# A change to a kernel

A Trainium2 kernel in raw Bass. Each change is traced through the code before it is run; then its result is given, and at the end why.

## The inputs

The reference program's inputs, by name, type and shape:

~~~text
x: float32 [32, 64, 256]
ctx_512: float32 [32, 64, 64]
L0_attn_q_w: float32 [256, 256]
L0_attn_q_b: float32 [256]
L0_attn_k_w: float32 [256, 256]
L0_attn_k_b: float32 [256]
L0_attn_v_w: float32 [256, 256]
L0_attn_v_b: float32 [256]
L0_attn_o_w: float32 [256, 256]
L0_attn_o_b: float32 [256]
L0_xattn_q_norm_w: float32 [256]
L0_xattn_k_norm_w: float32 [64]
L0_xattn_w_out: float32 [256, 256]
L0_ffn_Wq: float32 [256, 256]
L0_ffn_Wk: float32 [256, 256]
L0_ffn_Wv: float32 [256, 256]
L0_ffn_Wo: float32 [256, 256]
L0_ffn_w_ln1: float32 [256]
L0_ffn_w_ln2: float32 [256]
L0_ffn_Wr: float32 [8, 256]
L0_ffn_Wg: float32 [8, 512, 256]
L0_ffn_Wu: float32 [8, 512, 256]
L0_ffn_Wd: float32 [8, 256, 512]
L1_attn_w_qkv: float32 [384, 256]
L1_attn_b_qkv: float32 [384]
L1_attn_w_out: float32 [256, 256]
L1_attn_b_out: float32 [256]
L1_xattn_Wq: float32 [2048, 256]
L1_xattn_w_kc_q: float32 [16, 128, 192]
L1_xattn_w_kc_kv: float32 [16, 128, 64]
L1_xattn_W_qr: float32 [16, 192, 64]
L1_xattn_W_kr: float32 [16, 64, 64]
L1_xattn_Wo: float32 [256, 2048]
L1_ffn_weight_up: float32 [1024, 256]
L1_ffn_weight_down: float32 [256, 1024]
L1_ffn_norm_weight: float32 [256]
L1_ffn_gamma: float32 [256]
~~~

## The kernel

This version passes the check below. Parts that the changes do not touch are left out, as marked.

~~~python
from collections import namedtuple
from contextlib import ExitStack
import numpy as np
import concourse.bass as bass
from concourse import mybir
ALU = mybir.AluOpType
ACT = mybir.ActivationFunctionType
AX = mybir.AxisListType
F32 = mybir.dt.float32
BF16 = mybir.dt.bfloat16
F32R = mybir.dt.float32r
U32 = mybir.dt.uint32
# ... lines 13 to 15 left out
PAIRS = B // 2
# ... lines 17 to 42 left out
FFN = [("up", KC * HID), ("down", HID // P * D)]
EXPERT = [("gate", KC * I), ("up", KC * I), ("down", I // P * D)]
# ... lines 45 to 78 left out
def pipelined(eng, groups, per, stages, margin=2):
    deepest = max(lag for _, lag in stages)
    first = min(groups, -(-(deepest + margin) // per))
    for unit in range(first * per):
        for stage, lag in stages:
            if unit >= lag:
                stage((unit - lag) // per, (unit - lag) % per)
    if first < groups:
        with eng.Fori(first, groups) as i:
            for u in range(per):
                for stage, lag in stages:
                    stage(i + (u - lag) // per, (u - lag) % per)
    for unit in range(groups * per, groups * per + deepest):
        for stage, lag in stages:
            if unit - lag < groups * per:
                stage((unit - lag) // per, (unit - lag) % per)
# ... lines 95 to 102 left out
def decoder(nc, dram, out):
    with ExitStack() as ctx:
# ... lines 105 to 134 left out
        T, SM = part(tables, TABLES), part(small, SMALL)
# ... lines 136 to 154 left out
        ld = sems("ld", "x0 xt0 early0 x xt ctx tables causal small early l1a latent ffn expert0 expert1")
# ... lines 156 to 158 left out
        def stat_cols(slot, j, n=1):
            return stat[:, slot * 64 + j:slot * 64 + j + n]
        def dve_add_residual(L, i, slot, unit, pair, acc, out_ready, acc_times=1):
# ... lines 162 to 167 left out
            nc.vector.tensor_tensor(xn[:, slot], acc, X[:, pair, :], ALU.add).then_inc(L.s.y.sem, 1)
        def dve_norm_stats(L, unit, slot):
# ... lines 170 to 175 left out
            nc.vector.tensor_scalar(stat_cols(slot, 10), stat_cols(slot, 9), LN_EPS, None, ALU.add).then_inc(L.s.eps.sem, 1)
# ... lines 177 to 179 left out
        def dve_norm(L, unit, slot):
            wait_done(nc.vector, L.s.rstd, unit)
            nc.vector.tensor_scalar(xn[:, slot], xn[:, slot], stat_cols(slot, 8), stat_cols(slot, 11),
                                    ALU.subtract, ALU.mult).then_inc(L.s.xn.sem, 1)
        def pool_store_x(L, unit, slot, pair):
            wait_done(nc.gpsimd, L.s.xn if L.norm else L.s.y, unit)
            if L.twice:
                nc.gpsimd.tensor_tensor(X[:, pair, :], X[:, pair, :], xn[:, slot], ALU.add).then_inc(L.s.x_stored.sem, 1)
            else:
                nc.gpsimd.tensor_copy(X[:, pair, :], xn[:, slot]).then_inc(L.s.x_stored.sem, 1)
        def act_square(L, unit, slot):
            wait_done(nc.scalar, L.s.xn if L.norm else L.s.y, unit)
            wait_freed(nc.scalar, L.s.xtr if L.transposes else L.s.xo, unit, 2)
            nc.scalar.activation(xo[:, slot], xn[:, slot], ACT.Square, accum_out=stat_cols(slot, 12)).then_inc(L.s.ss.sem, 1)
        def dve_mean_square(L, unit, slot):
            wait_done(nc.vector, L.s.ss, unit)
            nc.vector.tensor_scalar(stat_cols(slot, 13), stat_cols(slot, 12), 1.0 / D, L.rms, ALU.mult,
                                    ALU.add).then_inc(L.s.ms.sem, 1)
        def pool_rms(L, unit, slot):
            wait_done(nc.gpsimd, L.s.ms, unit)
            nc.gpsimd.tensor_tensor(stat_cols(slot, 14), stat_cols(slot, 13), T.negsq, ALU.pow).then_inc(L.s.rr.sem, 1)
# ... lines 201 to 205 left out
            wait_freed(nc.tensor, L.s.xe, unit, 1)
            if L.v_ahead is not None:
                nc.tensor.wait_ge(L.s.vbd.sem, L.s.vbd.base + least(unit + 1 + L.v_ahead, PAIRS))
            if L.router:
                wait_freed(nc.tensor, L.s.lg, unit, 1)
            src = xo if L.rms else xn
            for kc in range(KC):
                mm = nc.tensor.transpose(ps[:, 5, kc * P:(kc + 1) * P], src[:, slot, kc * P:(kc + 1) * P], T.ident)
            mm.then_inc(L.s.xtr.sem, 1)
        def act_copy_xt(L, unit, slot):
            wait_done(nc.scalar, L.s.xtr, unit)
            if L.router:
                wait_freed(nc.scalar, L.s.xt_stored, unit, 2)
                wait_freed(nc.scalar, L.s.routed, unit, 2)
            for kc in range(KC):
                scale = L.xt_scale[:, kc:kc + 1] if L.xt_scale is not None else 1.0
                dst = xe[:, slot, kc, :] if L.router else XT[:, kc, bass.ds(unit * P, P)]
                a = nc.scalar.activation(dst, ps[:, 5, kc * P:(kc + 1) * P], ACT.Copy, scale=scale)
            a.then_inc(L.s.xe.sem, 1)
        def pool_store_xt(L, unit, slot, pair):
            wait_done(nc.gpsimd, L.s.xe, unit)
            high = x_parts[:, 0, :, bass.ds(pair * P, P)]
            nc.gpsimd.tensor_copy(high, xe[:, slot]).then_inc(L.s.x_high.sem, 1)
            wait_done(nc.gpsimd, L.s.x_high, unit)
            nc.gpsimd.tensor_tensor(x_parts[:, 1, :, bass.ds(pair * P, P)], xe[:, slot], high.bitcast(F32),
                                    ALU.subtract).then_inc(L.s.xt_stored.sem, 1)
        def wait_sublayer(eng, L):
            eng.wait_ge(L.s.x_stored.sem, L.s.x_stored.base + PAIRS)
            if L.router:
                wait_done(eng, L.s.lg, PAIRS - 1)
            if L.transposes:
                wait_done(eng, L.s.xt_stored if L.router else L.s.xe, PAIRS - 1)
            elif L.rms:
                wait_done(eng, L.s.xo, PAIRS - 1)
        lin = named(bias_x=True, norm=True, rms=1e-5, transposes=False, router=False, xt_scale=None, twice=False,
                              s=sems("lin", POST + " ready xts q_psum kv_psum qb kb vb low ex qk kvz kvz_masked att "
                                     "den rden an atr anT o xb vones"))
        qk = wk.kbd[:, 0:1024].rearrange("p (b n) -> p b n", b=2)
        qk_exp = wk.pT.rearrange("p (b n) -> p b n", b=2)
        v_one = wk.sd[:, 0:544].rearrange("p (b h n) -> p b h n", b=2, h=2)
        kvz = wk.sd[:, 544:1632].rearrange("p (b q n) -> p b q n", b=2, q=4)
        an = wk.qT.rearrange("p (b n) -> p b n", b=2)
        lin_rec = scores_inv
        def lin_pool():
            s = lin.s
            pool = nc.gpsimd
            pool.memset(v_one[:, :, :, 128:136], 1.0).then_inc(s.vones.sem, 1)
            cross_keys_pool()
            pool.wait_ge(ld.xt0.sem, ld.xt0.base + 16)
            pool.wait_ge(ld.x0.sem, ld.x0.base + 16)
            pool.wait_ge(ld.small.sem, ld.small.base + 16)
            pool.wait_ge(ld.tables.sem, ld.tables.base + 16)
            def load(i, k):
                u = 2 * i + k
                if isinstance(u, int) and u == FIRST:
                    pool.wait_ge(ld.xt.sem, ld.xt.base + 16)
                    pool.wait_ge(ld.x.sem, ld.x.base + 16)
                wait_freed(pool, s.kv_psum, u, 2)
                pool.tensor_copy(xts[:, k], XT[:, :, bass.ds(u * P, P)]).then_inc(s.xts.sem, 1)
# ... lines 265 to 273 stand in the diff
            pe.wait_ge(ld.early0.sem, ld.early0.base + 16)
            pe.wait_ge(ld.tables.sem, ld.tables.base + 16)
            def project(i, k):
                u = 2 * i + k
                wait_done(pe, s.xts, u)
                wait_freed(pe, s.qb, u, 2)
                for m in range(2):
                    for kc in range(KC):
                        mm = pe.matmul(ps[:, 2 + k, m * P:(m + 1) * P], early.l0_q[:, kc * D + m * P:kc * D + (m + 1) * P],
                                       xts[:, k, kc], start=kc == 0, stop=kc == 1)
                mm.then_inc(s.q_psum.sem, 1)
                wait_freed(pe, s.kb, u, 2)
                wait_freed(pe, s.vb, u, 2)
                for kc in range(KC):
                    mm = pe.matmul(ps[:, k, :], xts[:, k, kc], early.l0_kv[:, kc * 512:(kc + 1) * 512],
                                   start=kc == 0, stop=kc == 1)
                mm.then_inc(s.kv_psum.sem, 1)
            def sums(i, k):
                u = 2 * i + k
                wait_done(pe, s.qk, u)
                wait_done(pe, s.vb, u)
                pe.wait_ge(s.vones.sem, s.vones.base + 1)
                wait_freed(pe, s.kvz_masked, u, 1)
                for b in range(2):
                    for h in range(2):
                        r = slice(64 * b, 64 * b + 64)
                        mm = pe.matmul(ps[:, 4 + b, h * 136:(h + 1) * 136], qk[r, k, 256 + h * P:256 + (h + 1) * P],
                                       v_one[r, k, h, :], start=True, stop=True)
                mm.then_inc(s.kvz.sem, 1)
            def attend(i, k):
                u = 2 * i + k
                wait_done(pe, s.kvz_masked, u)
                wait_freed(pe, s.an, u, 1)
                for b in range(2):
                    for h in range(2):
                        mm = pe.matmul(ps[64 * b:64 * b + 64, 6, h * 136:(h + 1) * 136],
                                       qk[:, k, h * P + 64 * b:h * P + 64 * b + 64], kvz[:, k, 2 * b + h, :],
                                       start=True, stop=True)
                mm.then_inc(s.att.sem, 1)
            def turn(i, k):
                u = 2 * i + k
                wait_done(pe, s.an, u)
                wait_freed(pe, s.y, u, 1)
                for h in range(2):
                    mm = pe.transpose(ps[:, 7, 256 + h * P:256 + (h + 1) * P], an[:, k, h * P:(h + 1) * P], T.ident)
                mm.then_inc(s.atr.sem, 1)
            def project_out(i, k):
                u = 2 * i + k
                wait_done(pe, s.anT, u)
                wait_freed(pe, s.y, u, 1)
                for h in range(2):
                    mm = pe.matmul(ps[:, 7, 0:D], avT[:, k, h], early.l0_o[:, h * D:(h + 1) * D], start=h == 0, stop=h == 1)
                mm.then_inc(s.o.sem, 1)
            pipelined(pe, PAIRS // 2, 2, [(attend, 2), (project, 0), (sums, 1), (project_out, 3), (turn, 2)])
        def lin_act():
            s = lin.s
            act = nc.scalar
            act.wait_ge(ld.small.sem, ld.small.base + 16)
            act.wait_ge(ld.tables.sem, ld.tables.base + 16)
            act.activation(ident_bf[:, :], T.ident, ACT.Copy).then_inc(setup.ident.sem, 1)
            def bias_q(i, k):
                u = 2 * i + k
                wait_done(act, s.q_psum, u)
                wait_freed(act, s.att, u, 2)
                for m in range(2):
                    a = act.activation(qk[:, k, m * P:(m + 1) * P], ps[:, 2 + k, m * P:(m + 1) * P], ACT.Identity,
                                       bias=SM.l0_qb[:, m:m + 1])
                a.then_inc(s.qb.sem, 1)
            def exponent(i, k):
                u = 2 * i + k
                wait_done(act, s.low, u)
                act.activation(qk_exp[:, k], qk_exp[:, k], ACT.Exp).then_inc(s.ex.sem, 1)
            def copy_att(i, k):
                u = 2 * i + k
                wait_done(act, s.atr, u)
# ... lines 349 to 355 stand in the diff
            dve.wait_ge(ld.small.sem, ld.small.base + 16)
            dve.wait_ge(ld.tables.sem, ld.tables.base + 16)
            def bias_kv(i, k):
                u = 2 * i + k
                wait_done(dve, s.kv_psum, u)
                wait_freed(dve, s.kvz, u, 2)
                dve.tensor_tensor(qk[:, k, 256:512], ps[:, k, 0:256], SM.l0_kvb[:, 0:256], ALU.add).then_inc(s.kb.sem, 1)
                dve.tensor_tensor(v_one[:, k, :, 0:P], ps[:, k, 256:512].rearrange("p (h n) -> p h n", h=2),
                                  SM.l0_kvb[:, 256:512].rearrange("p (h n) -> p h n", h=2), ALU.add).then_inc(s.vb.sem, 1)
            def low(i, k):
                u = 2 * i + k
                wait_done(dve, s.qb, u)
                wait_done(dve, s.kb, u)
                wait_freed(dve, s.qk, u, 2)
                dve.tensor_scalar(qk_exp[:, k], qk[:, k], 0.0, None, ALU.min).then_inc(s.low.sem, 1)
            def elu(i, k):
                u = 2 * i + k
                wait_done(dve, s.ex, u)
                dve.scalar_tensor_tensor(out=qk[:, k], in0=qk[:, k], scalar=0.0, in1=qk_exp[:, k], op0=ALU.max,
                                         op1=ALU.add).then_inc(s.qk.sem, 1)
            def keep_heads(i, k):
                u = 2 * i + k
                wait_done(dve, s.kvz, u)
                wait_freed(dve, s.att, u, 2)
                mask = T.kvz_mask[:, None, :].broadcast_to([P, 2, 136])
                for b in range(2):
                    ins = dve.tensor_tensor(kvz[:, k, 2 * b:2 * b + 2, :], ps[:, 4 + b, 0:272].rearrange("p (h n) -> p h n", h=2),
                                            mask, ALU.mult)
                ins.then_inc(s.kvz_masked.sem, 1)
            def divide(i, k):
                u = 2 * i + k
                wait_done(dve, s.att, u)
                both = ps[:, 6, 0:272].rearrange("p (h n) -> p h n", h=2)
                den = scores_sum[:, k, :]
                dve.tensor_scalar(den.rearrange("p (h n) -> p h n", h=2), both[:, :, 128:136], 1e-6, None,
                                  ALU.add).then_inc(s.den.sem, 1)
                wait_done(dve, s.den, u)
                dve.reciprocal(lin_rec[:, k, :], den).then_inc(s.rden.sem, 1)
                wait_done(dve, s.rden, u)
                wait_freed(dve, s.atr, u, 2)
                for h in range(2):
                    rec = lin_rec[:, k, 8 * h:8 * h + 8, None].broadcast_to([P, 8, 16])
                    ins = dve.tensor_tensor(an[:, k, h * P:(h + 1) * P].rearrange("p (n e) -> p n e", n=8),
                                            both[:, h, 0:P].rearrange("p (n e) -> p n e", n=8), rec, ALU.mult)
                ins.then_inc(s.an.sem, 1)
            def post1(i, k):
                u = 2 * i + k
                dve_add_residual(lin, i, k, u, u, ps[:, 7, 0:D], s.o)
                dve_norm_stats(lin, u, k)
            def post3(i, k):
                u = 2 * i + k
                wait_freed(dve, lin.s.xo, u, 1)
                dve_mean_square(lin, u, k)
            def post4(i, k):
                u = 2 * i + k
                wait_done(dve, s.rr, u)
# ... lines 412 to 419 stand in the diff
        soft_sems = signals_of("soft", SOFT + " " + POST)
        counted = {n: 0 for n in (SOFT + " " + POST).split()}
        def soft(kind, drop, **k):
            signals = {}
            for n in counted:
                if n in drop.split():
                    continue
                signals[n] = Signal(soft_sems[n].sem, counted[n])
                times = k.get("upp", 1) if n in UNIT_STEPS else 1
                times *= {"rope": 3, "av": 2 if kind == "latent" else 1}.get(n, 1)
                counted[n] += 1 if n == "zero" else PAIRS * times
            if kind == "self0":
                signals["y"] = Signal(soft_sems["own_y"].sem)
            project = 1 if kind == "cross" else 0
            n = project + (1 if kind == "latent" else 2)
            turn_x = n + 5 if k.get("rms") else n + 4
            lags = named(project=project, scores=n, values_in=n + 1, turn=n + 2, out=n + 3, turn_x=turn_x, route=turn_x + 1)
            return named(**{**dict(lags=lags, kind=kind, upp=1, bias_x=False, norm=True, rms=None, transposes=True, router=False,
                                   xt_scale=None, v_ahead=3, masked=False, twice=False, s=named(**signals)), **k})
        QUANT = "xw amax gam inv_gam q1 q2 part down own_y"
        def only(names):
            return " ".join(n for n in counted if n not in names.split())
        cross = soft("cross", QUANT + " xt_stored x_high xts qk_psum v_psum xb avT1 routed lg", scale=0.25, rms=1e-5, xt_scale=SM.ln1, masked=True, v_ahead=None)
        causal_self = soft("self0", QUANT + " y rope qk_t xq kst xb avT1 stats aggr eps rstd xn", scale=0.25, norm=False, rms=1e-5,
                           xt_scale=SM.ln2, router=True, masked=True, twice=True)
        grouped = soft("self1", QUANT + " xt_stored x_high rope qk_t xq kst avT1 ss ms rr xo routed lg", scale=8.0 ** -0.5, bias_x=True, upp=2, v_ahead=1)
        latent = soft("latent", "x_high rope xq xts kbd qk_psum v_psum xb ss ms rr xo routed lg xtr xe xt_stored " + QUANT, scale=1.0,
                      v_ahead=None, transposes=False)
        ffn = soft("ffn", only("ss ms rr xw amax gam inv_gam q1 q2 xo xtr xe scored exped pt0 pt1 ptc0 ptc1 part down o y stats aggr "
                               "eps rstd xn x_stored"), transposes=False)
        qry = named(**signals_of("qry", "q mult add t out"), high=Signal(lin.s.ex.sem, PAIRS), low=Signal(lin.s.qk.sem, PAIRS),
                    sent=[Signal(ld.x0.sem, 16), Signal(ld.xt0.sem, 16)],
                    back=[Signal(ld.expert0.sem, 16 * E // 2), Signal(ld.expert1.sem, 16 * E // 2)])
        xq = wk.xts.rearrange("p (b n) -> p b n", b=2)
        kst = kT[:, :, 1, :]
        k_rope = mid[:, 0:1024].rearrange("p (t n) -> p t n", t=PAIRS)
        rope_w = mid[:, 1024:1536].rearrange("p (b n) -> p b n", b=2)
        k_tmp = mid[:, 1536:4608].rearrange("p (b t n) -> p b t n", b=3, t=PAIRS)
        qts = wk.kbd.rearrange("p (b h t) -> p b h t", b=2, h=8)
        fold_o = big[:, 4096:6144].rearrange("p (n c) -> p n c", n=8)
        cT = work[:, 0:1024].rearrange("p (n t) -> p n t", n=8)
        logits = sbuf("logits", [P, PAIRS, E])
        def at(L, i, k):
            return 2 * L.upp * i + k, k % 2, 2 * i + k // L.upp, k // L.upp, k % L.upp
        def run(eng, L, stages):
            pipelined(eng, PAIRS // 2, 2 * L.upp, stages, margin=2 * L.upp)
        def soft_pe(L):
            s, pe = L.s, nc.tensor
            def project(i, k):
                u, us, p, slot, a = at(L, i, k)
                if a:
                    return
                if L.kind in ("cross", "latent"):
                    if L.kind == "cross":
                        wait_done(pe, s.xq, p)
                        wait_freed(pe, s.q, p, 1)
                    wait_done(pe, s.kst, p)
                    wait_freed(pe, s.k, p, 1)
                    if L.kind == "cross":
# ... lines 479 to 535 left out
            def turn(i, k):
# ... lines 537 to 598 left out
            def turn_x(i, k):
# ... lines 600 to 610 left out
            stages = [(turn, g.turn), (scores, g.scores)] + ([(route, g.route)] if L.router else []) + [(project_out, g.out)]
            stages += ([(turn_x, g.turn_x)] if L.transposes else []) + [(project, g.project)]
            run(pe, L, stages + ([(project_values, g.values_in)] if L.kind in ("self0", "self1") else []) + [(values, g.turn)])
        def soft_act(L):
# ... lines 615 to 667 left out
            def exponent(i, k):
# ... lines 669 to 671 left out
            def square(i, k):
                u, us, p, slot, a = at(L, i, k)
                act_square(L, p, slot)
# ... lines 675 to 699 left out
            stages = [(copy_pt, g.turn)] + ([(copy_logits, g.route)] if L.router else []) + ([(square, g.out + 1)] if L.rms else [])
            stages += [(copy_xt, g.turn_x)] if L.transposes else []
            stages += [(exponent, g.scores), (copy_qkv, g.project)]
            stages += [(copy_av, g.turn), (spread_v, g.values_in)]
            run(act, L, stages)
        def soft_dve(L):
# ... lines 706 to 718 left out
            def inverse_sum(i, k):
                u, us, p, slot, a = at(L, i, k)
                wait_done(dve, s.exped, u)
                dve.tensor_reduce(scores_sum[:, us], sd[:, us].rearrange("p (n t) -> p n t", t=64), AX.X,
                                  ALU.add).then_inc(s.summed.sem, 1)
# ... lines 724 to 731 left out
            def spread_v(i, k):
# ... lines 733 to 738 left out
                for b in range(2):
                    rb = slice(64 * b, 64 * b + 64)
                    for x in range(2):
# ... lines 742 to 745 left out
                        ins = dve.tensor_tensor(dst, src, bias, ALU.add)
# ... lines 747 to 753 left out
            def add(p, slot):
# ... lines 755 to 758 left out
            stages = [(copy_pt, g.turn)] + ([(post(lambda p, slot: dve_scale_rms(L, p, slot)), g.out + 2)] if L.rms else [])
            if L.rms:
                stages += [(post(lambda p, slot: dve_mean_square(L, p, slot)), g.out + 1)]
            stages += [(top, g.scores), (below_top, g.scores), (post(add), g.out), (inverse_sum, g.scores)]
            if L.norm:
                stages += [(post(lambda p, slot: dve_norm(L, p, slot)), g.out)]
# ... lines 765 to 767 left out
        def soft_pool(L):
            s, pool = L.s, nc.gpsimd
            pool.memset(wk.vbd, 0.0).then_inc(s.zero.sem, 1)
            def load(i, k):
# ... lines 772 to 774 left out
                if L.kind in ("cross", "latent"):
# ... lines 776 to 791 left out
                    for m in range(2):
                        ins = pool.tensor_tensor(xq[:, slot, m * P:(m + 1) * P].rearrange("p (c g d) -> p c g d", c=2, g=4),
                                                 by_tile(xr)[:, m], by_tile(part2)[:, m], ALU.add)
# ... lines 795 to 798 left out
                if L.bias_x:
                    pool.tensor_tensor(X[:, p, :], X[:, p, :], SM.l1_ob, ALU.add).then_inc(s.xb.sem, 1)
# ... lines 801 to 813 left out
            def divide(i, k):
# ... lines 815 to 826 left out
            if L.rms:
                stages += [(post(lambda p, slot: pool_rms(L, p, slot)), g.out + 1)]
            if L.norm:
                stages += [(post(lambda p, slot: pool_rstd(L, p, slot)), g.out)]
            stages += [(divide, g.scores), (post(lambda p, slot: pool_store_x(L, p, slot, p)), g.out), (spread_k, g.project)]
            if L.router:
                stages += [(post(lambda p, slot: pool_store_xt(L, p, slot, p)), g.turn_x)]
            run(pool, L, stages)
        def cross_keys_dve():
# ... lines 836 to 847 left out
            step(dve.tensor_reduce(ss, sq, AX.X, ALU.add))
            dve.tensor_scalar(ss, ss, 1.0 / DC, 1e-5, ALU.mult, ALU.add).then_inc(s.key_ms.sem, 1)
# ... lines 850 to 858 left out
            dve.tensor_tensor(k_rope, sq, part2, ALU.add).then_inc(s.keys.sem, 1)
# ... lines 860 to 870 left out
        moe = sems("moe", "top idx gap ex one p1 p2 idxf hot hot1 hot2 cw cwe gu silu h h_high h_low w_high w_low down acc")
# ... lines 872 to 886 left out
        def route_dve():
# ... lines 888 to 897 left out
            dve.tensor_scalar(share[:, 1], share[:, 0], 1.0, None, ALU.add).then_inc(moe.one.sem, 1)
# ... lines 899 to 913 left out
            dve.tensor_tensor(cw[:, :, :].rearrange("p e t -> p t e"), hot[:, 0], hot[:, 1], ALU.add).then_inc(moe.cw.sem, 1)
# ... lines 915 to 919 left out
        def moe_pe():
            pe = nc.tensor
            def gate_up(i, k):
# ... lines 923 to 925 left out
                for m in range(MT):
                    j = MT * u + m
                    wait_freed(pe, moe.h, j, 2)
                    for n, name in enumerate(("gate", "up")):
                        for y, (a, b) in enumerate(PRODUCTS):
                            w = (expert[slot][a].gate, expert[slot][a].up)[n]
# ... lines 932 to 935 left out
            def down(i, k):
                u, us, e, slot, c = moe_place(i, k)
                for t in range(4):
                    j = 4 * u + t
                    wait_freed(pe, moe.acc, j, 4)
                    for m in range(MT):
                        if t == 0:
                            pe.wait_ge(moe.h_low.sem, MT * u + m + 1)
                        for y, (a, b) in enumerate(PRODUCTS):
                            mm = pe.matmul(ps[:, 4 + t, 0:D], hidden[:, us, a, m, t * P:(t + 1) * P],
                                           expert[slot][b].down[:, m * D:(m + 1) * D], start=m + y == 0, stop=m + y == MT + 1)
                    mm.then_inc(moe.down.sem, 1)
            pipelined(pe, E // 2, 2 * CHUNKS, [(gate_up, 0), (down, 1)])
        def moe_act():
            act = nc.scalar
            def gate(i, k):
                u, us, e, slot, c = moe_place(i, k)
                for m in range(MT + 1):
# ... lines 954 to 958 left out
                    if m == 0:
                        wait_freed(act, moe.down, u, 2, 4)
# ... lines 961 to 963 left out
            pipelined(act, E // 2, 2 * CHUNKS, [(gate, 0)])
        def moe_dve():
            dve = nc.vector
            def gated(i, k):
                u, us, e, slot, c = moe_place(i, k)
                wait_freed(dve, moe.down, u, 2, 4)
# ... lines 970 to 978 left out
            def accumulate(i, k):
# ... lines 980 to 982 left out
                for t in range(4):
                    wait_done(dve, moe.down, 4 * u + t)
# ... lines 985 to 987 left out
                    dve.scalar_tensor_tensor(out=X[:, q], in0=ps[:, 4 + t, 0:D], scalar=cwe[:, slot, q:q + 1], in1=X[:, q],
                                             op0=ALU.mult, op1=ALU.add).then_inc(moe.acc.sem, 1)
            pipelined(dve, E // 2, 2 * CHUNKS, [(gated, 0), (accumulate, 1)])
# ... lines 991 to 1013 left out
        norm = named(stats=Signal(moe.top.sem, PAIRS), aggr=Signal(moe.idx.sem, PAIRS), eps=Signal(moe.gap.sem, 1),
                     rstd=Signal(moe.ex.sem, 1), x=Signal(lin.s.an.sem, PAIRS), xtr=Signal(lin.s.atr.sem, PAIRS),
                     xe=Signal(lin.s.anT.sem, PAIRS))
# ... lines 1017 to 1019 left out
        def norm_dve():
# ... lines 1021 to 1027 left out
            dve.tensor_scalar(norm_rstd, norm_moments[:, :, 1], LN_EPS, None, ALU.add).then_inc(norm.eps.sem, 1)
# ... lines 1029 to 1048 left out
        fold = named(**signals_of("fold", "psum act dve kv"), low=Signal(lin.s.low.sem, PAIRS),
                     x_high=Signal(lin.s.kb.sem, PAIRS), x_low=Signal(lin.s.vb.sem, PAIRS))
# ... lines 1051 to 1100 left out
        def fold_copies_dve():
# ... lines 1102 to 1115 left out
            for at0 in range(8):
                dve.wait_ge(fold.act.sem, H1 + 8 + at0 + 1)
                dve.tensor_tensor(fold_s[1][:, at0 // 2, at0 % 2], fold_s_full[:, at0 // 2, at0 % 2],
                                  fold_s[0][:, at0 // 2, at0 % 2].bitcast(F32), ALU.subtract).then_inc(fold.low.sem, 1)
# ... lines 1120 to 1129 left out
        def rotate_kv_dve():
# ... lines 1131 to 1139 left out
            dve.tensor_tensor(ctx_tok[:, :, :], t1, t2, ALU.add).then_inc(fold.kv.sem, 1)
# ... lines 1141 to 1145 left out
        def query_pe():
# ... lines 1147 to 1161 left out
            def to_keys(i, k):
                u = 4 * i + k
                wait_freed(pe, qry.out, u, 1, 2)
                for pair in range(2):
                    pe.wait_ge(qry.low.sem, qry.low.base + 3 * u + 2 + pair)
# ... lines 1167 to 1172 left out
            pipelined(pe, TOK // GT, 4, [(make, 0), (to_keys, 1)])
# ... lines 1174 to 1176 left out
        def query_dve():
            dve = nc.vector
            def low(u, t, b):
                wait_rotated_freed(dve, u, t)
                wait_done(dve, qry.high, 3 * u + t)
                dve.tensor_tensor(rotated[:, 1, t], turned[:, b, 0::2], rotated[:, 0, t].bitcast(F32), ALU.subtract).then_inc(qry.low.sem, 1)
            def mult(i, k):
                u = 4 * i + k
                for t in range(3):
# ... lines 1186 to 1188 left out
                    wait_freed(dve, qry.low, j, 2)
# ... lines 1190 to 1194 left out
                    if t:
                        low(u, t - 1, 1 - b)
                    elif not (isinstance(u, int) and u < 1):
                        low(u - 1, 2, 1 - b)
            pipelined(dve, TOK // GT, 4, [(mult, 0)])
            low(4 * (TOK // GT) - 1, 2, (3 * 3 + 2) % 2)
        def query_pool():
            pool = nc.gpsimd
            def combine(i, k):
                u = 4 * i + k
                for t in range(3):
# ... lines 1206 to 1209 left out
                    pool.tensor_tensor(turned[:, b, 2], turned[:, b, 2], turned[:, b, 3], ALU.add).then_inc(qry.add.sem, 1)
            pipelined(pool, TOK // GT, 4, [(combine, 0)])
        def query_act():
            act = nc.scalar
            def high(i, k):
                u = 4 * i + k
                for t in range(3):
                    b = (3 * k + t) % 2
                    wait_rotated_freed(act, u, t)
                    wait_done(act, qry.add, 3 * u + t)
# ... lines 1220 to 1226 left out
            pipelined(act, TOK // GT, 4, [(copy, 1), (high, 0)])
        def query_sync():
            sp = nc.sync
            for u in range(4 * (TOK // GT)):
                for pair in range(2):
                    sp.wait_ge(qry.out.sem, 2 * u + pair + 1)
                    at0 = u // 4 * GT
                    sp.dma_start(q_lat[:, 2 * (u % 4) + pair, at0:at0 + GT], outgoing[:, pair]).then_inc(qry.sent[pair].sem, 16)
            sp.dma_start(mid[:, 0:4096], dram["ffn"]).then_inc(ld.ffn.sem, 16)
            for n in range(2):
                wait_done(sp, qry.sent[n], 4 * (TOK // GT) - 1, 16)
            for p in range(PAIRS):
                wait_freed(sp, latent.s.scored, p, 2)
                sp.dma_start(qts[:, p % 2], q_lat[:, :, p * P:(p + 1) * P]).then_inc(qry.back[p % 2].sem, 16)
        tern = sems("tern", "sums total mean inv scaled rounded up down gs")
        fw = part(mid, FFN)
        up_q = XT[:, 0, 0:KC * HID // 2].bitcast(BF16)
        tst = sbuf("tst", [P, 8])
        xq_t = sbuf("xq_t", [P, 2, KC, P], BF16)
        gs = small[:, pieces(SMALL)[0]["f_gamma"][0]:pieces(SMALL)[0]["f_gamma"][1]]
        def ternary_dve():
            dve = nc.vector
            dve.wait_ge(ld.ffn.sem, 16)
            for n, w in enumerate((fw.up, fw.down)):
                dve.tensor_reduce(tst[:, n:n + 1], w, AX.X, ALU.add, apply_absolute_value=True).then_inc(tern.sums.sem, 1)
            dve.wait_ge(tern.total.sem, 1)
            dve.tensor_scalar(tst[:, 2:4], ps[:, 0, 0:2], 1.0 / (D * HID), 1e-8, ALU.mult, ALU.max).then_inc(tern.mean.sem, 1)
            dve.wait_ge(tern.mean.sem, 1)
            dve.reciprocal(tst[:, 4:6], tst[:, 2:4]).then_inc(tern.inv.sem, 1)
            dve.wait_ge(tern.inv.sem, 1)
            for n, w in enumerate((fw.up, fw.down)):
                dve.tensor_scalar(w, w, tst[:, 4 + n:5 + n], ROUND, ALU.mult, ALU.add).then_inc(tern.scaled.sem, 1)
                dve.wait_ge(tern.scaled.sem, n + 1)
                dve.tensor_scalar(w, w, ROUND, 1.0, ALU.subtract, ALU.min).then_inc(tern.rounded.sem, 1)
                dve.wait_ge(tern.rounded.sem, n + 1)
                dve.tensor_scalar((up_q, down_q)[n], w, -1.0, None, ALU.max).then_inc((tern.up, tern.down)[n].sem, 1)
            dve.tensor_scalar(gs, SM.f_gamma, tst[:, 3:4], None, ALU.mult).then_inc(tern.gs.sem, 1)
        def ternary_pe():
            nc.tensor.wait_ge(tern.sums.sem, 2)
            nc.tensor.matmul(ps[:, 0, 0:2], ones[:, :], tst[:, 0:2], start=True, stop=True).then_inc(tern.total.sem, 1)
        ffn_pT = big_r[:, 0:4096].rearrange("p (b x n t) -> p b x n t", b=2, x=2, n=8)
        down_q = mid_r[:, KC * HID:KC * HID + HID // P * D]
        def run_ffn(eng, stages):
            pipelined(eng, PAIRS // 4, 4, [((lambda i, k, f=f: f(4 * i + k, k % 2, k)), lag) for f, lag in stages], margin=4)
        def ffn_act():
            s, act = ffn.s, nc.scalar
            def square(p, slot, quad):
                wait_freed(act, s.xo, p, 2)
                act.activation(xo[:, slot], X[:, p, :], ACT.Square, accum_out=stat_cols(slot, 12)).then_inc(s.ss.sem, 1)
            def copy_x(p, slot, quad):
                wait_done(act, s.xtr, p)
                wait_freed(act, s.scored, p, 2)
                act.activation(xq_t[:, slot], ps[:, 5, 0:256].rearrange("p (k t) -> p k t", k=KC), ACT.Copy).then_inc(s.xe.sem, 1)
            def gate(p, slot, quad):
                wait_done(act, s.scored, p)
                wait_done(act, s.part, p)
                wait_freed(act, s.pt1, p, 2)
                for n in range(2):
                    ins = act.activation(sd[:, slot, n * 512:(n + 1) * 512], ps[:, n, :], ACT.Silu, scale=stat_cols(quad, 20))
                ins.then_inc(s.exped.sem, 1)
            def high_part(p, slot, quad):
                wait_freed(act, s.o, p, 2)
                for half, full in enumerate((s.pt0, s.pt1)):
# ... lines 1290 to 1296 stand in the diff
                                (lambda p, slot, quad: pool_store_x(ffn, p, slot, p), 6)])
        def ffn_dve():
            s, dve = ffn.s, nc.vector
            xw = wk.xe.rearrange("p (b n) -> p b n", b=2)
            def mean_square(p, slot, quad):
                dve_mean_square(named(s=s, rms=1e-6), p, slot)
            def quantize(p, slot, quad):
                wait_done(dve, s.rr, p)
                wait_freed(dve, s.q1, p, 2)
                dve.scalar_tensor_tensor(out=xw[:, slot], in0=X[:, p, :], scalar=stat_cols(slot, 14), in1=SM.f_nw, op0=ALU.mult,
                                         op1=ALU.mult).then_inc(s.xw.sem, 1)
                wait_done(dve, s.xw, p)
                dve.tensor_reduce(stat_cols(slot, 16), xw[:, slot], AX.X, ALU.max, apply_absolute_value=True).then_inc(s.amax.sem, 1)
                wait_done(dve, s.amax, p)
                dve.tensor_scalar(stat_cols(slot, 17), stat_cols(slot, 16), 1e-8, None, ALU.max).then_inc(s.gam.sem, 1)
                wait_done(dve, s.gam, p)
                wait_freed(dve, s.exped, p, 4)
                dve.reciprocal(stat_cols(slot, 18), stat_cols(slot, 17)).then_inc(s.inv_gam.sem, 1)
                dve.tensor_scalar(stat_cols(quad, 20), stat_cols(slot, 17), 1.0 / 127.0, tst[:, 2:3], ALU.mult,
                                  ALU.mult).then_inc(s.part.sem, 1)
                wait_done(dve, s.inv_gam, p)
                dve.tensor_scalar(xw[:, slot], xw[:, slot], 127.0, stat_cols(slot, 18), ALU.mult, ALU.mult).then_inc(s.q1.sem, 1)
                wait_done(dve, s.q1, p)
                dve.tensor_scalar(xw[:, slot], xw[:, slot], ROUND, ROUND, ALU.add, ALU.subtract).then_inc(s.q2.sem, 1)
                wait_done(dve, s.q2, p)
                wait_freed(dve, s.xtr, p, 2)
                dve.tensor_scalar(xo[:, slot], xw[:, slot], 127.0, -127.0, ALU.min, ALU.max).then_inc(s.xo.sem, 1)
            def low_part(p, slot, quad):
                for half in range(2):
                    dve.wait_ge(s.ptc0.sem, s.ptc0.base + 2 * p + half + 1)
                    high = ffn_pT[:, slot, 0, 4 * half:4 * half + 4]
                    dve.tensor_tensor(ffn_pT[:, slot, 1, 4 * half:4 * half + 4], ps[:, 2 + half, :].rearrange("p (n t) -> p n t", n=4),
                                      high.bitcast(F32), ALU.subtract).then_inc(s.ptc1.sem, 1)
            def add(p, slot, quad):
                wait_done(dve, s.o, p)
                wait_freed(dve, s.x_stored, p, 2)
                dve.tensor_tensor(xn[:, slot], ps[:, 7, 0:D], gs, ALU.mult).then_inc(s.down.sem, 1)
                wait_done(dve, s.down, p)
# ... lines 1335 to 1341 stand in the diff
            pe.wait_ge(tern.down.sem, 1)
            def turn_x(p, slot, quad):
                wait_done(pe, s.xo, p)
                wait_freed(pe, s.xe, p, 1)
                for kc in range(KC):
                    mm = pe.transpose(ps[:, 5, kc * P:(kc + 1) * P], xo[:, slot, kc * P:(kc + 1) * P], T.ident)
                mm.then_inc(s.xtr.sem, 1)
            def up(p, slot, quad):
                wait_done(pe, s.xe, p)
                wait_freed(pe, s.exped, p, 1)
                for n in range(2):
                    for kc in range(KC):
                        mm = pe.matmul(ps[:, n, :], xq_t[:, slot, kc], up_q[:, kc * HID + n * 512:kc * HID + (n + 1) * 512],
                                       start=kc == 0, stop=kc == 1)
                mm.then_inc(s.scored.sem, 1)
            def turn(p, slot, quad):
                wait_done(pe, s.exped, p)
                for half, full in ((0, s.pt0), (1, s.pt1)):
                    if not (isinstance(p, int) and p < 1):
                        pe.wait_ge(s.ptc1.sem, s.ptc1.base + 2 * p - 1 + half)
                    for n in range(4):
                        mm = pe.transpose(ps[:, 2 + half, n * P:(n + 1) * P], sd[:, slot, (4 * half + n) * P:(4 * half + n + 1) * P],
                                          T.ident)
                    mm.then_inc(full.sem, 1)
            def down(p, slot, quad):
                wait_done(pe, s.ptc1, p, 2)
                wait_freed(pe, s.y, p, 1)
                for n in range(8):
                    for x in range(2):
# ... lines 1371 to 1377 stand in the diff
        @block.sync
        def _(sp):
            x_rows, x_cols = dram["x"].rearrange("(t p) c -> p t c", p=P), dram["x_t"].rearrange("p (k t) -> p k t", k=KC)
            sp.dma_start(ctx_tok[:, :, :], dram["ctx"].rearrange("(t p) c -> p t c", p=P)).then_inc(ld.ctx.sem, 16)
            sp.dma_start(tables[:, :], dram["tables"]).then_inc(ld.tables.sem, 16)
            sp.dma_start(small[:, :], dram["small"]).then_inc(ld.small.sem, 16)
            sp.dma_start(XT[:, :, 0:FIRST * P], x_cols[:, :, 0:FIRST * P]).then_inc(ld.xt0.sem, 16)
            sp.dma_start(big[:, 0:2048], dram["early"][:, 0:2048]).then_inc(ld.early0.sem, 16)
            sp.dma_start(X[:, 0:FIRST], x_rows[:, 0:FIRST]).then_inc(ld.x0.sem, 16)
            sp.dma_start(XT[:, :, FIRST * P:], x_cols[:, :, FIRST * P:]).then_inc(ld.xt.sem, 16)
            sp.dma_start(X[:, FIRST:], x_rows[:, FIRST:]).then_inc(ld.x.sem, 16)
            sp.dma_start(big[:, 2048:4624], dram["early"][:, 2048:]).then_inc(ld.early.sem, 16)
            sp.dma_start(big[:, 12288:12800], dram["causal"]).then_inc(ld.causal.sem, 16)
            sp.dma_start(raw[0], dram["experts"][0]).then_inc(ld.expert0.sem, 16)
            wait_sublayer(sp, cross)
            for e in range(1, E):
                if e >= 2:
                    sp.wait_ge(moe.down.sem, 4 * CHUNKS * (e - 1))
                sp.dma_start(raw[e % 2], dram["experts"][e]).then_inc((ld.expert0, ld.expert1)[e % 2].sem, 16)
            sp.wait_ge(moe.down.sem, 4 * CHUNKS * E)
            sp.dma_start(mid[:, 0:1920], dram["l1a"]).then_inc(ld.l1a.sem, 16)
            sp.dma_start(big[:, :], dram["latent"]).then_inc(ld.latent.sem, 16)
            query_sync()
            y = out.rearrange("(t p) c -> p t c", p=P)
            for q in range(4):
                wait_done(sp, LAST.s.x_stored, 4 * q + 3)
                sp.dma_start(y[:, 4 * q:4 * q + 4], X[:, 4 * q:4 * q + 4, :]).then_inc(stored.y.sem, 16)
            sp.wait_ge(stored.y.sem, 64)
        @block.gpsimd
        def _(pool):
            pool.memset(ones[:, :], 1.0).then_inc(setup.ones.sem, 1)
            lin_pool()
            wait_sublayer(pool, lin)
            split_expert(0)
            pool.wait_ge(prep.s.keys.sem, 1)
            pool.wait_ge(prep.s.rope_w.sem, 3)
            soft_pool(cross)
            wait_sublayer(pool, cross)
            soft_pool(causal_self)
            wait_sublayer(pool, causal_self)
            moe_pool()
            pool.wait_ge(moe.acc.sem, 16 * E)
            norm_pool()
            pool.wait_ge(norm.xe.sem, norm.xe.base + PAIRS // 2)
            soft_pool(grouped)
            wait_sublayer(pool, grouped)
            split_x_pool()
            pool.wait_ge(fold.kv.sem, 4)
            query_pool()
            pool.wait_ge(qry.out.sem, TOK // GT * 8)
            soft_pool(latent)
            wait_sublayer(pool, latent)
            ffn_pool()
        @block.tensor
        def _(pe):
            lin_pe()
            wait_sublayer(pe, lin)
            pe.wait_ge(ld.early.sem, 16)
            pe.wait_ge(setup.causal.sem, 1)
# ... lines 1437 to 1451 left out
            pe.wait_ge(fold.low.sem, fold.low.base + 8)
# ... lines 1453 to 1460 left out
        def _(act):
            lin_act()
            wait_sublayer(act, lin)
# ... lines 1464 to 1484 left out
        def _(dve):
            cross_keys_dve()
            lin_dve()
            wait_sublayer(dve, lin)
# ... lines 1489 to 1520 left out
def layouts(i):
# ... lines 1522 to 1547 left out
    ffn = {"up": halves(i["L1_ffn_weight_up"].T), "down": halves(i["L1_ffn_weight_down"].T)}
    experts = [pack({"gate": halves(i["L0_ffn_Wg"][e].T), "up": halves(i["L0_ffn_Wu"][e].T),
                     "down": halves(i["L0_ffn_Wd"][e].T)}, EXPERT) for e in range(E)]
    return {
        "x": np.ascontiguousarray(x), "x_t": halves(np.ascontiguousarray(x.T)), "ctx": i["ctx_512"].reshape(TOK, DC),
        "tables": shape_tables(), "causal": causal_table(), "small": pack(small, SMALL), "early": pack(early, EARLY),
        "l1a": pack(l1a, L1A), "latent": pack(latent, LATENT), "ffn": pack(ffn, FFN), "experts": np.stack(experts, 0),
# ... lines 1555 to 1566 left out
~~~

## The check

Each version is built for the chip and then run in the instruction-level simulator with its race detector on. The run must end, and the outputs must be finite and agree with the reference within bounds. A version can fail by a data race, a semaphore race, a deadlock, NaN or inf, wrong values, a read of memory that it has not written, or a refusal by the build. The simulator fills memory that was never written with NaN and refuses most reads of bytes that still belong to an earlier tile. The race detector takes semaphore waits and drains, with what follows from them, as order. Queue order serves between TensorE's matmuls and transposes, except in the row-tile case below; on another engine it does not order a compute instruction's write after an earlier compute instruction's read, whatever the distance. It also counts as data races, when nothing orders them, two engines on one PSUM bank and 32-partition quadrant, reads included; two matmuls from different row tiles of one tiling mode into one bank and quadrant; and two Pool instructions in which different Q7 cores both read or both write the same 16 partitions, the cores being counted from each operand's start partition. A wait on an engine's compute instruction covers its earlier compute instructions. Most reads of SBUF or PSUM bytes last written under another tensor's name are refused, padding included.

## Change 1, to the kernel above

~~~diff
--- before.py
+++ after.py
@@ -265,9 +265,9 @@
                 pool.tensor_tensor(X[:, u, :], X[:, u, :], SM.l0_ob, ALU.add).then_inc(s.xb.sem, 1)
             pipelined(pool, PAIRS // 2, 2, [
                 (load, 0),
+                (lambda i, k: pool_rms(lin, 2 * i + k, k), 5),
                 (lambda i, k: pool_rstd(lin, 2 * i + k, k), 4),
-                (lambda i, k: pool_store_x(lin, 2 * i + k, k, 2 * i + k), 4),
-                (lambda i, k: pool_rms(lin, 2 * i + k, k), 4)])
+                (lambda i, k: pool_store_x(lin, 2 * i + k, k, 2 * i + k), 4)])
         def lin_pe():
             s = lin.s
             pe = nc.tensor
@@ -349,7 +349,7 @@
                 wait_freed(act, s.o, u, 2)
                 act.activation(avT[:, k], ps[:, 7, 256:512].rearrange("p (a t) -> p a t", a=2), ACT.Copy).then_inc(s.anT.sem, 1)
             pipelined(act, PAIRS // 2, 2, [(bias_q, 0), (exponent, 0), (copy_att, 2),
-                                            (lambda i, k: act_square(lin, 2 * i + k, k), 3)])
+                                            (lambda i, k: act_square(lin, 2 * i + k, k), 4)])
         def lin_dve():
             s = lin.s
             dve = nc.vector
@@ -412,8 +412,8 @@
                 dve.tensor_scalar(XT[:, :, bass.ds(u * P, P)], xn[:, k].rearrange("p (a c) -> p a c", a=2),
                                   stat_cols(k, 14), None, ALU.mult).then_inc(s.xo.sem, 1)
             pipelined(dve, PAIRS // 2, 2, [
-                (divide, 2), (bias_kv, 0), (low, 0), (keep_heads, 1), (post1, 3), (elu, 0),
-                (lambda i, k: dve_norm(lin, 2 * i + k, k), 3), (post3, 3), (post4, 3)])
+                (post4, 5), (divide, 2), (bias_kv, 0), (low, 0), (post3, 4), (keep_heads, 1), (post1, 3), (elu, 0),
+                (lambda i, k: dve_norm(lin, 2 * i + k, k), 3)])
         SOFT = ("rope qk_t xts xq kst qk_psum v_psum q k kbd vbd scored maxed subbed exped summed inv normed pt0 pt1 ptc0 ptc1 "
                 "av avT avT1 o xb routed lg zero xw amax gam inv_gam q1 q2 part down own_y x_high")
         UNIT_STEPS = "scored maxed subbed exped summed inv normed pt0 pt1 ptc0 ptc1 av avT".split()
@@ -1290,7 +1290,7 @@
                     wait_done(act, full, p)
                     act.activation(ffn_pT[:, slot, 0, 4 * half:4 * half + 4], ps[:, 2 + half, :].rearrange("p (n t) -> p n t", n=4),
                                    ACT.Copy).then_inc(s.ptc0.sem, 1)
-            run_ffn(act, [(high_part, 4), (copy_x, 2), (gate, 3), (square, 0)])
+            run_ffn(act, [(gate, 3), (copy_x, 2), (high_part, 4), (square, 0)])
         def ffn_pool():
             run_ffn(nc.gpsimd, [(lambda p, slot, quad: pool_rstd(ffn, p, slot), 6),
                                 (lambda p, slot, quad: pool_rms(ffn, p, slot), 0),
@@ -1335,7 +1335,7 @@
                 dve.scalar_tensor_tensor(out=xn[:, slot], in0=X[:, p, :], scalar=2.0, in1=xn[:, slot], op0=ALU.mult,
                                          op1=ALU.add).then_inc(s.y.sem, 1)
                 dve_norm_stats(ffn, p, slot)
-            run_ffn(dve, [(add, 6), (low_part, 4), (quantize, 1), (lambda p, slot, quad: dve_norm(ffn, p, slot), 6), (mean_square, 0)])
+            run_ffn(dve, [(add, 6), (quantize, 1), (low_part, 4), (lambda p, slot, quad: dve_norm(ffn, p, slot), 6), (mean_square, 0)])
         def ffn_pe():
             s, pe = ffn.s, nc.tensor
             pe.wait_ge(tern.up.sem, 1)
@@ -1371,7 +1371,7 @@
                         mm = pe.matmul(ps[:, 7, 0:D], ffn_pT[:, slot, x, n], down_q[:, n * D:(n + 1) * D],
                                        start=n + x == 0, stop=n + x == 8)
                 mm.then_inc(s.o.sem, 1)
-            run_ffn(pe, [(turn, 4), (turn_x, 2), (down, 5), (up, 3)])
+            run_ffn(pe, [(up, 3), (turn_x, 2), (turn, 4), (down, 5)])
         STOP = 6
         LAST = {1: lin, 2: cross, 3: None, 4: grouped, 5: latent, 6: ffn}[STOP]
         block = ctx.enter_context(nc.Block())
~~~

### Trace

1. Diff in order.
 - lin_pool: `pool_rms` goes from lag 4 (last) to lag 5, ahead of rstd and store_x. It touches stat columns 13 and 14 and semaphores ms, rr.
 - lin_act: `act_square` goes from lag 3 to lag 4. It touches xo[:, slot], stat column 12, ss.
 - lin_dve: `post4` goes from lag 3 to 5 and first; `post3` from lag 3 to 4, now between `low` and `keep_heads`. They touch stat 13, XT, ms, xo.
 - ffn_act: gate comes before copy_x, high_part third. PSUM banks 0, 1, 5, 2, 3.
 - ffn_dve: quantize comes before low_part.
 - ffn_pe: order up, turn_x, turn, down. Banks 0/1, 5, 2/3, 7.

2. Unrolling. `first = min(groups, -(-(deepest + margin) // per))` with per 2 and margin 2. Pool: deepest 5 gives ceil(7/2) = 4 groups (before: 6/2 = 3). DVE: 4 (before: ceil(5/2) = 3). ACT: deepest 4 gives 3, before ceil(5/2) = 3. A longer prologue turns more units into Python ints, and in the loop every stage index is at least `first * per - lag`, 8 - 5 = 3 on DVE and 6 - 4 = 2 on ACT. Nothing negative arises.

3. lin Pool. At trip n: load(n), rms(n-5), rstd(n-4), store_x(n-4). rms(n-5) waits ms(n-5), from post3(n-5) in DVE trip n-1. rstd(n-4) follows it and waits eps(n-4), from post1(n-4), also DVE trip n-1. DVE trip n-1 ends with dve_norm(n-4), which waits rstd(n-4) of Pool trip n. Could rms, now ahead of rstd, close a circle with that? post3(n-5) stands before dve_norm(n-4) in the DVE list, so ms comes without rstd(n-4). Those two engines alone form no circle.

4. lin DVE at trip n: post4(n-5), divide(n-2), bias_kv(n), low(n), post3(n-4), keep_heads(n-1), post1(n-3), elu(n), dve_norm(n-3). post4(n-5) waits `s.rr`, from Pool trip n, rms(n-5), whose ms(n-5) comes from DVE trip n-1. That closes backward in time. post3(n-4) begins with `wait_freed(dve, lin.s.xo, u, 1)`, needing xo of n-5, issued at the head of the same trip. Then `wait_done(nc.vector, L.s.ss, unit)` needs square(n-4).

5. What does square(n-4) need? ACT trip n is bias_q(n), exponent(n), copy_att(n-2), square(n-4), in one queue. ScalarE is strict FIFO in the Trainium skill, and its stream halts at an unmet wait, so square cannot pass copy_att. Its own waits are met: xn(n-4) from DVE trip n-1, and xo(n-6), also DVE trip n-1. exponent(n) needs low(n), ahead of post3 in DVE trip n, so that is met. bias_q(n) needs q_psum(n), and PE gives it in trip n from xts(n).

6. copy_att(n-2) does `wait_done(act, s.atr, u)`, so it needs turn(n-2) of PE trip n. PE trip n: attend(n-2), project(n), sums(n-1), project_out(n-3), turn(n-2). turn has two waits: `wait_done(pe, s.an, u)`, met by divide(n-2), which DVE issues before post3; and `wait_freed(pe, s.y, u, 1)`, which with one buffer asks that y(n-3) be done. The body of `wait_freed` is left out, but its uses fix the meaning: two-slot buffers such as xts[:, k] are guarded with 2, single PSUM regions with 1. Here bank 7 is the single region: turn writes columns 256:512 of the bank that post1 reads at `ps[:, 7, 0:D]`.

7. Who raises y(n-3)? `dve_add_residual` ends with `.then_inc(L.s.y.sem, 1)`, called in post1. post1(n-3) is in DVE trip n, after post3(n-4). So the chain is:
 - DVE post3(n-4) waits ss(n-4);
 - ACT square(n-4) stands behind copy_att(n-2), which waits atr(n-2);
 - PE turn(n-2) waits y(n-3);
 - DVE post1(n-3) stands behind post3(n-4).
 The chain returns to its start.

8. With numbers: the first trip in which post3 runs is unit 4 (lag 4). Trip 3 on DVE ran divide(1), bias_kv(3), low(3), keep_heads(2), post1(0), elu(3), norm(0); y has risen by 1. Trip 3 on PE: turn(1) waited y(0), which post1(0) supplied with no post3 ahead of it. Norm(0) needs rstd(0), Pool trip 4: load(4), then rstd(0); rms only starts at unit 5, so that is met. Trip 4: DVE issues divide(2), bias_kv(4), low(4), then post3(0), whose xo wait asks for nothing, then ss +1. ACT does bias_q(4), exponent(4), then halts in copy_att(2) on atr of 3 increments. PE does attend(2), project(4), sums(3), project_out(1), then halts in turn(2), which needs y = 2 increments; only post1(0) has run. post1(1) stands behind post3(0). No other stage raises lin's y, ss or atr while lin runs.

9. Could the old order have carried the same circle? Before, DVE had `(post1, 3)` ahead of `(post3, 3)`, so y(n-3) was raised before DVE waited on ss(n-3). The circle comes from post3(n-4) standing ahead of post1(n-3) while square(n-4) stands behind copy_att(n-2). Lag 4 for square does not help, since square(n-4) shares an ACT trip with copy_att(n-2).

10. FFN places, briefly. PE trip n: up(n-3) needs xe(n-3) and exped(n-4), both ACT trip n-1. turn(n-4) needs exped(n-4) and ptc1 of n-5, DVE trip n-1. down(n-5) needs y(n-6), the first DVE stage of trip n, whose o(n-6) comes from PE trip n-1. ACT gate(n-3) needs scored(n-3), first in PE trip n; quantize(n-1) needs rr(n-1), Pool trip n-1. No circle there.

11. FFN memory: square(n) overwrites xo[:, slot], read by turn_x(n-2). copy_x(n-2) still precedes square(n) on ACT and waits xtr(n-2), so that read is ordered. Banks 2/3: `pe.wait_ge(s.ptc1.sem, ...2 * p - 1 + half)` guards each half still.

12. Forecast: the lin layer should stop at unit 4, with DVE, ACT and PE waiting on one another on every schedule. The earlier trips lack the moved stages, so no fault of the change comes sooner. The remaining doubt is the unprinted body of `wait_freed`. A deadlock is expected.

Verdict before the run: it deadlocks (chance of passing: 3 in 100).

### Result

The version deadlocked.

~~~text
DeadlockException: Deadlock detected!
simulate(): machine quiescent with 22 timeline(s) still parked — deadlock:
  core 0 I-10966: parked on SemWait { wait: SyncWait { sync_type: semaphore, id: 126, ant_name: Some("lin_ss"), wait_mode: sem_ge_imm, wait_value: Some(1), wait_reg: None }, receive_overhead_ns: 7 }
  core 0 I-1693: parked on SemWait { wait: SyncWait { sync_type: semaphore, id: 119, ant_name: Some("lin_y"), wait_mode: sem_ge_imm, wait_value: Some(2), wait_reg: None }, receive_overhead_ns: 29 }
  core 0 I-220: parked on SemWait { wait: SyncWait { sync_type: semaphore, id: 127, ant_name: Some("lin_ms"), wait_mode: sem_ge_imm, wait_value: Some(1), wait_reg: None }, receive_overhead_ns: 35 }
[cut]
~~~

## Trying a fix

Steps 7 and 8 hold. `lin_ss` 1 is DVE's post3(0), `lin_y` 2 is PE's turn(2), and `lin_ms` 1 is Pool's pool_rms(0); the list is cut. Squaring ahead of `copy_att` supplies ss and keeps post3's xo wait before post1 overwrites xn.

~~~diff
--- before.py
+++ after.py
@@ -349,6 +349,6 @@
                 wait_freed(act, s.o, u, 2)
                 act.activation(avT[:, k], ps[:, 7, 256:512].rearrange("p (a t) -> p a t", a=2), ACT.Copy).then_inc(s.anT.sem, 1)
-            pipelined(act, PAIRS // 2, 2, [(bias_q, 0), (exponent, 0), (copy_att, 2),
-                                            (lambda i, k: act_square(lin, 2 * i + k, k), 4)])
+            pipelined(act, PAIRS // 2, 2, [(bias_q, 0), (exponent, 0),
+                                            (lambda i, k: act_square(lin, 2 * i + k, k), 4), (copy_att, 2)])
         def lin_dve():
             s = lin.s
~~~

Square(n-4) needs xn(n-4) and xo(n-6), both from DVE trip n-1, and exponent(n) needs only low(n), ahead of post3. So ss arrives without atr, post1 raises y, and turn then frees copy_att. Lags and counts stay as changed; bank 7 stays ordered by y and atr. The remaining risk is a left-out wait in `dve_add_residual`, or a race in the reordered FFN that the deadlock hid. Chance of passing: 88 in 100.

The patched version passed the check.

The pass confirms that the circle is gone and that no race or second fault showed behind it in the check (not run on a chip). The patch cures the fault and keeps every lag of the change. It gives up `copy_att(n-2)` running ahead of `act_square(n-4)`. Listing `post1` ahead of `post3` on DVE would also open the circle, but that was not tried. The FFN reorderings were not tested alone.

## Why change 1 failed

The rule comes from the code and the message: an engine's stream stops at an unmet wait, so nothing listed later can meet it. Before the change `post1` stood ahead of `post3` in the same trip on DVE, so y rose before DVE waited for ss, and `act_square` could stand behind `copy_att`. A chip would hang too, because the Trainium skill's debugging page names unsatisfiable semaphore waits as a cause of hangs (not run).

The trace in hindsight. The forecast of a deadlock was right, and steps 6 to 8 decided it. Step 10 holds: `pool_rms` has lag 0 in `ffn_pool`, so rr(n-1) comes from Pool trip n-1, and the patched version passes with the FFN reorderings kept.

Step 6 took the meaning of `wait_freed` from its uses, as its body is left out; the printed `lin_y` value agrees with that reading. Step 3 leaned on left-out `pool_rstd` and `dve_norm_stats` lines.

To carry over. When stages of a software pipeline are reordered on one engine, take each wait of a stage moved earlier and follow its producer through everything queued ahead of it on the other engines. If that path needs a signal that only a stage now queued behind that wait can give, in the same trip or a later one, it deadlocks.
